# A change to a kernel

A Trainium2 kernel in raw Bass. Each change is traced through the code before it is run; then its result is given, and at the end why.

## The inputs

From the reference program:

~~~python
kernel_name = 'mk_seq_postln_d1_jaxref_r8_22b9d2'
_drawn_inputs = setup_inputs
def setup_inputs(seed: int=0):
    np.random.seed(seed)
    _w = jnp.asarray
    def _L0_attn_setup():
        import jax, jax.numpy as jnp
        import numpy as np
        B, S, E, H = (8, 128, 128, 16)
        EPS = 0.001
        key = jax.random.key(seed)
        ks = jax.random.split(key, 5)
        x = jax.random.normal(ks[0], (B, S, E), dtype=jnp.float32)
        Wq = jax.random.normal(ks[1], (E, E), dtype=jnp.float32) * 0.02
        Wk = jax.random.normal(ks[2], (E, E), dtype=jnp.float32) * 0.02
        Wv = jax.random.normal(ks[3], (E, E), dtype=jnp.float32) * 0.02
        rel_table = jax.random.normal(ks[4], (2 * S - 1, H), dtype=jnp.float32) * 0.02
        gamma = jnp.ones((E,), dtype=jnp.float32)
        beta = jnp.zeros((E,), dtype=jnp.float32)
        return {'x': x, 'Wq': Wq, 'Wk': Wk, 'Wv': Wv, 'rel_table': rel_table, 'gamma': gamma, 'beta': beta}
    _L0_attn_in = _L0_attn_setup()
    def _L0_ffn_setup():
        import jax, jax.numpy as jnp
        import numpy as np
        TOP_K = 4
        key = jax.random.key(seed)
        ks = jax.random.split(key, 5)
        B, T, D = (2, 128, 128)
        P, PD = (32, 32)
        return {'x': jax.random.normal(ks[0], (B, T, D), dtype=jnp.float32), 'hasher_w': jax.random.normal(ks[1], (PD, D), dtype=jnp.float32) * 0.03, 'keys': jax.random.normal(ks[2], (P, PD), dtype=jnp.float32) * 0.1, 'values_down': jax.random.normal(ks[3], (P, D, PD), dtype=jnp.float32) * 0.01, 'values_up': jax.random.normal(ks[4], (P, PD, D), dtype=jnp.float32) * 0.01, 'scale': jnp.full((1,), 0.1, dtype=jnp.float32)}
    _L0_ffn_in = _L0_ffn_setup()
    _d = {'L0_attn_x': _L0_attn_in['x'], 'L0_attn_Wq': _L0_attn_in['Wq'], 'L0_attn_Wk': _L0_attn_in['Wk'], 'L0_attn_Wv': _L0_attn_in['Wv'], 'L0_attn_rel_table': _L0_attn_in['rel_table'], 'L0_attn_gamma': _L0_attn_in['gamma'], 'L0_attn_beta': _L0_attn_in['beta'], 'L0_ffn_hasher_w': _L0_ffn_in['hasher_w'], 'L0_ffn_keys': _L0_ffn_in['keys'], 'L0_ffn_values_down': _L0_ffn_in['values_down'], 'L0_ffn_values_up': _L0_ffn_in['values_up'], 'L0_ffn_scale': _L0_ffn_in['scale']}
    _x0 = _d['L0_attn_x']
    _d['L0_attn_x'] = jax.random.normal(jax.random.fold_in(jax.random.key(seed), 1), (4, 512, 128), dtype=_x0.dtype)
    del _x0
    return _d
def setup_inputs(seed=0):
    import zlib
    import numpy as np
    out = dict(_drawn_inputs(seed))
    spreads = {'L0_attn_gamma': (1.0, 0.2), 'L0_attn_beta': (0.0, 0.1)}
    factors = {'L0_attn_Wq': 8.0,
     'L0_attn_Wk': 8.0,
     'L0_ffn_hasher_w': 42.005,
     'L0_ffn_keys': 41.407,
     'L0_ffn_values_down': 44.173,
     'L0_ffn_values_up': 40.714}
    for name, (base, spread) in spreads.items():
        noise = np.random.default_rng([zlib.crc32(name.encode()), seed]).standard_normal(out[name].shape)
        drawn = base * np.exp(spread * noise) if base else spread * noise
        out[name] = jnp.asarray(drawn.astype(out[name].dtype))
    for name, factor in factors.items():
        out[name] = (out[name] * factor).astype(out[name].dtype)
    return out
~~~

## The kernel

This version passes the check below. Parts that the changes do not touch are left out, as marked.

~~~python
import concourse.bass as bass
from concourse import mybir
from contextlib import ExitStack
def bass_postln_attention_product_key_ffn(nc, x, w_q, w_k, w_v, rel_table, gamma, beta,
                                          hasher_w, keys, values_down, values_up, ffn_scale, out):
    F32, BF16 = mybir.dt.float32, mybir.dt.bfloat16
    ALU, ACT, AX = mybir.AluOpType, mybir.ActivationFunctionType, mybir.AxisListType
    B, S, E = x.shape
    H = rel_table.shape[1]
    D = E // H
    P = 128
    C = S // P
    J = 4
    G = H // J
    U = G * C
    NE, PD = keys.shape
    NJ = P // PD
    FJ = NE // NJ
    PAIRS, HALF_TILE = G // 2, 16
    TOPK = 4
    PARTS = 3
    TERMS = PARTS * PARTS * D
    SHIFT_ROW = 96
    SCORE_SCALE = float(E) ** -0.5
# ... lines 25 to 30 left out
    EPS_ATTENTION, EPS_LN = 1e-3, 1e-5
# ... lines 32 to 38 left out
    with ctx:
# ... lines 40 to 43 left out
        def sem(name):
            return ctx.enter_context(nc.semaphore(name))
        ident, ident_bf = sb("ident", [P, P]), sb("ident_bf", [P, P], BF16)
        minus_half, zeros = sb("minus_half", [P, C]), sb("zeros", [P, NE])
        wq_sb, wk_sb, wv_sb = sb("wq_sb", [P, E]), sb("wk_sb", [P, E]), sb("wv_sb", [P, E])
        gamma_sb, beta_sb = sb("gamma_sb", [P, E]), sb("beta_sb", [P, E])
        hasher_sb, keys_sb, keys_t = sb("hasher_sb", [PD, E]), sb("keys_sb", [NE, PD]), sb("keys_t", [PD, NE])
        sim_w = sb("sim_w", [P, NE])
        down_sb = sb("down_sb", [P, NE, PD])
        up_sb = sb("up_sb", [P, FJ, E])
        scale_sb, half_scale = sb("scale_sb", [P, 1]), sb("half_scale", [P, 1])
        rel_win = sb("rel_win", [P, NWIN // P, P])
        rel_t = sb("rel_t", [P, NWIN])
        x_sb = sb("x_sb", [P, B, C, E])
# ... lines 58 to 62 left out
        q_stack, k_stack = sb("q_stack", [P, H, S], BF16), sb("k_stack", [P, H, S], BF16)
# ... lines 64 to 67 left out
        probs = sb("probs", [P, 2, J, S])
        o_sb = sb("o_sb", [P, S])
        rsum = sb("rsum", [P, C, J, 2])
        attn = sb("attn", [P, C, E])
        bias_t = sb("bias_t", [P, 2, S])
        bias_v = sb("bias_v", [P, C, H, B, D])
        z = sb("z", [P, C, E])
        stats, mv = sb("stats", [P, C, 6]), sb("mv", [P, C, 2])
        late_stats, late_mv = sb("late_stats", [P, C, 6]), sb("late_mv", [P, C, 2])
        late_veps, late_rstd = sb("late_veps", [P, C]), sb("late_rstd", [P, C])
        veps, rstd = sb("veps", [P, C]), sb("rstd", [P, C])
        x1, x1_t = sb("x1", [P, C, E]), sb("x1_t", [P, S])
        sim, top = sb("sim", [P, C, NE]), sb("top", [P, C, 8])
        sdiff, sexp = sb("sdiff", [P, C, NE]), sb("sexp", [P, C, NE])
        above, ties, rank = sb("above", [P, C, NE]), sb("ties", [P, C, NE]), sb("rank", [P, C, NE])
        keep, mask, wexp = sb("keep", [P, C, NE]), sb("mask", [P, C, NE]), sb("wexp", [P, C, NE])
        n_above, wsum, winv, wscale = sb("n_above", [P, C]), sb("wsum", [P, C]), sb("winv", [P, C]), sb("wscale", [P, C])
        w_tok, w_res = sb("w_tok", [P, C, NE]), sb("w_res", [P, C, NE])
# ... lines 86 to 88 left out
        tanh_sb = sb("tanh_sb", [P, 3, S])
        hid = sb("hid", [P, FJ, S])
        y, y_out = sb("y", [P, C, E]), sb("y_out", [P, C, E])
        st_ps = pb("st_ps", [P, 3, S])
        sm_ps = pb("sm_ps", [P, 2, S])
        ov_ps = pb("ov_ps", [P, S])
        mi_ps = pb("mi_ps", [P, S])
        si_ps = pb("si_ps", [P, S])
        stack_dram = nc.dram_tensor("stack_dram", [B, 2, H, D * PARTS * PARTS, S], BF16, kind="Internal").ap()
# ... lines 98 to 114 left out
        scores_ready, probs_ready, pv_done = sem("scores_ready"), sem("probs_ready"), sem("pv_done")
        sm_ready, max_ready = sem("sm_ready"), sem("max_ready")
        shift_chain, shift_split = sem("shift_chain"), sem("shift_split")
        v_ready, o_copied, rsum_ready = sem("v_ready"), sem("o_copied"), sem("rsum_ready")
        xb_ready = sem("xb_ready")
        misc_ready, misc_done, hidden_made = sem("misc_ready"), sem("misc_done"), sem("hidden_made")
        side_ready, side_done = sem("side_ready"), sem("side_done")
        dve_step, pool_step, act_step = sem("dve_step"), sem("pool_step"), sem("act_step")
# ... lines 123 to 128 stand in the diff
            if t == 0 and u < C:
                return [divmod(k, C) for k in range(EARLY + u * (C + 1), EARLY + (u + 1) * (C + 1))]
            return [(u + LEAD, c) for c in range(C) if more or u + LEAD < U]
        JOBS = {0: (["up0", "up1"], ["o1"]), 1: (["up2", "up3"], []), 2: (["shift1", "up4"], ["up5"]),
                3: (["up6"], ["up7"]), 4: ([], []), 5: ([], ["x1t"]),
                6: (["shift2", "sim"], ["down0"]), 7: ([], ["down1"]), 8: ([], ["o0", "down2"]),
                9: (["shift3"], ["down3"]), 10: ([], ["wt", "down4"]), 11: (["w0"], ["down5", "w1"]),
# ... lines 136 to 141 stand in the diff
        def is_misc(n):
            return n[:2] != "up" and n not in SIDE
        def is_kept(n):
            return is_misc(n) and n[:4] != "down"
        def is_side(n):
            return n in SIDE
        FIRST, SECOND, EVERY, LAST_ONE, TAIL = ((True, False, True, False), (True, True, True, False), (True,) * 4,
                                                (True, True, False, True), (False, True, False, True))
        KINDS = [FIRST, SECOND] + [EVERY] * (B - 3) + [LAST_ONE, TAIL]
        def here(n, attention, experts, more, late):
            if n in SPREAD and not attention:
# ... lines 153 to 159 stand in the diff
            before = 0 if counted is is_side else 1
            before += sum(counted(n) for kind in KINDS[:t] for n in jobs_of(kind))
            if t == B + 1:
                return before + 1
            names = jobs_of(KINDS[t])
            return before + sum(counted(n) for n in names[:names.index(name) + 1])
        def shift_job(t, g, counted):
            if g:
# ... lines 168 to 181 stand in the diff
            return next(n for n in range(1, 5) if score_bank((k - n) % (U * J)) == score_bank(k))
        DVE_STEPS = ["astats", "amv", "bstats", "bmv", "top", "above", "ties", "n_above", "rank", "keep", "mask",
                     "wexp", "wsum", "winv", "wscale", "w"]
        LATE_STEPS = ["cstats", "cmv"]
        POOL_STEPS = ["bias", "aeps", "acentre", "apow", "ascale", "gamma", "resid", "beps", "bcentre", "bpow",
                      "bscale", "sdiff"]
        LATE_POOL = ["ceps", "ccentre", "cpow"]
        ACT_STEPS = ["tanh0", "tanh1", "sexp"] + [f"tanh{j}" for j in range(2, FJ)]
# ... lines 190 to 203 stand in the diff
            return [(st_ps[:, 0, :], st_ps[:, 2, :]), (st_ps[:, 1, :], st_ps[:, 0, :])][(g - CG) % 2]
        def split_count(b, a):
            return 2 * (b - 1) + a + 1
        def is0(t):
            return t == 0
# ... lines 209 to 216 stand in the diff
            def load_slice(t, g):
                if not is0(t):
                    sp.wait_ge(scores_ready, (t - 1) * (J * U) + J * C * (g + 1))
# ... lines 220 to 289 left out
            def store(f):
                sp.wait_ge(y_made, f + 1)
# ... lines 292 to 299 stand in the diff
                n, m = t * G + g, neg_max[:, g % 2, :]
                pool.wait_ge(max_ready, n * (J * C) + J * C)
                if not (is0(t) and g == 0):
                    pool.wait_ge(misc_ready, shift_job(t, g - 1, is_misc) if g else shift_job(t - 1, G - 1, is_misc))
# ... lines 304 to 319 left out
            def norm(f, k, eps, dst, src, centre=True):
                made, done = (late_step, late_pool) if k == "c" else (dve_step, pool_step)
                m, v, scale = (late_mv, late_veps, late_rstd) if k == "c" else (mv, veps, rstd)
                pool.wait_ge(made, dve_at(f, k + "mv"))
                apart(pool)
                nc.gpsimd.tensor_scalar(v[:], m[:, :, 1], eps, None, ALU.add).then_inc(done, 1)
                if centre:
                    nc.gpsimd.tensor_tensor(dst, src, m[:, :, 0:1].to_broadcast([P, C, E]), ALU.subtract) \
                        .then_inc(done, 1)
                pool.wait_ge(done, pool_at(f, k + "eps"))
                nc.gpsimd.tensor_tensor(scale[:], v[:], minus_half[:], ALU.pow).then_inc(done, 1)
                if centre:
                    pool.wait_ge(done, pool_at(f, k + "pow"))
                    return nc.gpsimd.tensor_tensor(dst, dst, scale[:].unsqueeze(2).to_broadcast([P, C, E]), ALU.mult)
            def weigh(f, t, j):
                pool.wait_ge(hidden_made, hidden_count(f, j))
                if t < B:
                    pool.wait_ge(side_done, job(t, f"w{j}", is_side))
                else:
                    pool.wait_ge(tail_copied, TAIL_POOL.index(j) + 1)
                nc.gpsimd.tensor_tensor(hid[:, j], hid[:, j], w_rows[:, j], ALU.mult).then_inc(weighed, 1)
            def split_weights(f):
                pool.wait_ge(dve_step, dve_at(f, "w"))
                if f:
                    pool.wait_ge(side_ready, job(f, "wt", is_side))
                    apart(pool)
                nc.gpsimd.tensor_copy(w_parts[:, :, 0, :], w_tok[:]).then_inc(w_chain, 1)
                pool.wait_ge(w_chain, f * 3 + 1)
                nc.gpsimd.tensor_sub(w_res[:], w_tok[:], w_parts[:, :, 0, :]).then_inc(w_chain, 1)
                pool.wait_ge(w_chain, f * 3 + 2)
                nc.gpsimd.tensor_copy(w_parts[:, :, 1, :], w_res[:]).then_inc(w_chain, 1)
                pool.wait_ge(w_chain, f * 3 + 3)
                nc.gpsimd.tensor_sub(w_parts[:, :, 2, :], w_res[:], w_parts[:, :, 1, :]).then_inc(w_split, 1)
# ... lines 353 to 399 left out
            def round_(t, attention, experts, more, late):
# ... lines 401 to 403 left out
                if experts and attention:
                    pool.wait_ge(misc_done, job(t, f"o{PAIRS - 1}", is_kept))
                    nc.gpsimd.tensor_tensor(z[:].rearrange("p c (h d) -> p c h d", d=D),
                                            attn[:].rearrange("p c (h d) -> p c h d", d=D),
# ... lines 408 to 418 stand in the diff
                                            ALU.mult).then_inc(pool_step, 1)
                    pool.wait_ge(pool_step, pool_at(f, "gamma"))
                    nc.gpsimd.tensor_tensor(z[:], z[:], x_sb[:, f], ALU.add).then_inc(pool_step, 1)
                    if late:
                        pool.wait_ge(side_done, job(t, f"up{FJ - 1}", is_side))
                    norm(f, "b", EPS_LN, x1[:], z[:]).then_inc(pool_step, 1)
# ... lines 425 to 430 left out
                if experts:
                    pool.wait_ge(dve_step, dve_at(f, "top"))
                    nc.gpsimd.tensor_tensor(sdiff[:], sim[:], top[:, :, 0:1].to_broadcast([P, C, NE]),
                                            ALU.subtract).then_inc(pool_step, 1)
                if attention:
                    if more:
                        fetch_values(t + 1, 1)
# ... lines 438 to 444 stand in the diff
                        fetch_values(t + 1, 2)
                        split_shift(t + 1, 0)
                    if experts:
                        for j in range(FJ // 2, FJ):
                            weigh(f, t, j)
            def late_norm(f):
# ... lines 451 to 457 stand in the diff
                return nc.scalar.activation(dst, src, ACT.Copy, scale=scale)
            def middle_parts(b):
                for a in range(2):
                    act.wait_ge(*((last_resid, a + 1) if b == B - 1 else (resid_made, 2 * b + a + 1)))
                    copy(parts[:, b, a, 1, :], resid[:, b % 2, a]).then_inc(mid_made if b else first_mid, 1)
# ... lines 463 to 534 left out
            def expert_copy(t, name):
# ... lines 536 to 547 left out
                elif name in SPREAD:
                    j = int(name[1:])
                    act.wait_ge(side_ready, job(t, name, is_side))
                    if t > 1:
                        act.wait_ge(weighed, hidden_count(f - 1, j))
                    copy(w_rows[:, j], si_ps[:]).then_inc(side_done, 1)
# ... lines 554 to 560 stand in the diff
                        if name.startswith("shift") and here(name, attention, experts, more, late):
                            shift_copy(*((t, int(name[5:])) if name != "shift0" else (t + 1, 0)))
# ... lines 563 to 565 left out
                for u in range(U):
# ... lines 567 to 575 left out
                    if u == 8 and experts:
                        act.wait_ge(pool_step, pool_at(t - 1, "sdiff"))
                        nc.scalar.activation(sexp[:], sdiff[:], ACT.Exp).then_inc(act_step, 1)
                    if attention:
# ... lines 580 to 588 stand in the diff
            def resids(b):
                for a in range(2):
# ... lines 591 to 612 left out
            def attend(t, n, in_round):
                name = f"o{n}"
                if is_side(name):
                    dve.wait_ge(side_ready, job(in_round, name, is_side))
                else:
                    dve.wait_ge(misc_ready, job(in_round, name, is_misc))
                bank, done = (si_ps, side_done) if is_side(name) else (mi_ps, misc_done)
                o = bank[:].rearrange("p (c j k w) -> p c j k w", c=C, j=J, k=2)
                nc.vector.reciprocal(rsum[:], o[:, :, :, :, D]).then_inc(rsum_ready, 1)
                dve.wait_ge(rsum_ready, t * PAIRS + n + 1)
                for k in range(2):
                    g = 2 * n + k
                    i = nc.vector.tensor_tensor(attn[:, :, g * J * D:(g + 1) * J * D].rearrange("p c (j d) -> p c j d", d=D),
# ... lines 626 to 631 stand in the diff
                into, _, done = norm_buffers(k)
                for c in chunks:
                    i = nc.vector.bn_stats(into[:, c, :], src[:, c, :])
                if c == C - 1:
                    i.then_inc(done, 1)
            def mv_of(f, k):
                of, into, done = norm_buffers(k)
                dve.wait_ge(done, dve_at(f, k + "stats"))
                apart(dve)
                for c in range(C):
                    i = nc.vector.bn_aggr(into[:, c, :], of[:, c, :])
                i.then_inc(done, 1)
            def after(f, name):
                dve.wait_ge(dve_step, dve_at(f, name))
            def step(i):
                i.then_inc(dve_step, 1)
            def flat(a):
# ... lines 649 to 692 stand in the diff
                elif at == (2, 0):
# ... lines 694 to 696 left out
                elif at == ((3, 1) if late else (4, 2)):
                    dve.wait_ge(pool_step, pool_at(f, "resid"))
                    stats_of(f, "b", z, FIRST_HALF)
                elif at == ((3, 2) if late else (4, 3)):
# ... lines 701 to 707 stand in the diff
                        i = nc.vector.max(top[:, c, :], sim[:, c, :])
                    step(i)
                elif at == (7, 1):
                    after(f, "top")
                    fourth = top[:, :, TOPK - 1:TOPK].to_broadcast([P, C, NE])
# ... lines 713 to 743 left out
                elif at == (9, 3):
# ... lines 745 to 754 stand in the diff
                nc.vector.scalar_tensor_tensor(out=flat(y), in0=flat(x1), scalar=2.0, in1=si_ps[:],
                                               op0=ALU.mult, op1=ALU.add).then_inc(side_done, 1)
            def late_stats_of(f, in_round, chunks=range(C)):
                dve.wait_ge(side_done, job(in_round, f"up{FJ - 1}", is_side))
                stats_of(f, "c", y, chunks)
            def round_(t, attention, experts, more, late):
                for u in range(U):
                    maxima = maxima_of(t, u, more) if attention else []
                    for s in range(C):
                        for pos_c in maxima[s:s + 1] if s < C - 1 else maxima[s:]:
# ... lines 765 to 770 stand in the diff
                            elif (u, s) in ((4, 1), (4, 2)):
                                late_stats_of(t - 2, t, FIRST_HALF if s == 1 else SECOND_HALF)
                            elif (u, s) == (4, 3):
                                mv_of(t - 2, "c")
# ... lines 775 to 792 stand in the diff
        @block.tensor
        def _(pe):
# ... lines 795 to 841 left out
            def values(t, u):
                n, g, kc = t * U + u, u // C, u % C
                if kc == 0:
# ... lines 845 to 852 stand in the diff
                i.then_inc(pv_done, 1)
            def turn(dst, src, idn):
                return nc.tensor.transpose(dst, src, idn)
            def up(f, j, in_round):
                if j == 0:
# ... lines 858 to 873 stand in the diff
                    up(t - 2, int(name[2:]), t)
                    return
                bank, ready = (si_ps, side_ready) if is_side(name) else (mi_ps, misc_ready)
                if is_side(name):
# ... lines 878 to 894 stand in the diff
                    for c in range(C):
                        i = turn(bank[:, c * P:(c + 1) * P], o_sb[:, c * P:(c + 1) * P], ident[:])
                elif name.startswith("shift"):
                    g = int(name[5:])
# ... lines 899 to 909 stand in the diff
                    for c in range(C):
# ... lines 911 to 918 left out
                elif name in SPREAD:
                    pe.wait_ge(side_done, job(t, "wt", is_side))
                    i = spread_weights(bank[:, :], int(name[1:]))
                else:
# ... lines 923 to 929 stand in the diff
                return nc.tensor.matmul(bank, spread[:, j].rearrange("r n p -> r (n p)"), w_t[:], start=True, stop=True)
# ... lines 931 to 989 left out
            def round_(t, attention, experts, more, late):
                kind = (attention, experts, more, late)
                def jobs(half):
                    for name in half:
                        if here(name, *kind):
# ... lines 995 to 1002 stand in the diff
                            maximum_scores(t, *pos_c)
# ... lines 1004 to 1018 left out
                    score(3)
# ... lines 1020 to 1033 stand in the diff
    import numpy as np
    import concourse.bacc as bacc
# ... lines 1036 to 1042 left out
        args.append(nc.dram_tensor(name, a.shape, _mybir.dt.from_np(a.dtype), kind="ExternalInput").ap())
# ... lines 1044 to 1047 left out
~~~

## The check

Each version is built for the chip and then run in the instruction-level simulator with its race detector on. The run must end, and the outputs must be finite and agree with the reference within bounds. A version can fail by a data race, a semaphore race, a deadlock, NaN or inf, wrong values, a read of memory that it has not written, or a refusal by the build. The simulator fills memory that was never written with NaN and refuses most reads of bytes that still belong to an earlier tile.

## Change 1, to the kernel above

~~~diff
--- before.py
+++ after.py
@@ -123,6 +123,8 @@
         spread_made, w_split, w_chain = sem("spread_made"), sem("w_split"), sem("w_chain")
         tail_spread, tail_copied = sem("tail_spread"), sem("tail_copied")
         tail_made, late_step, late_pool = sem("tail_made"), sem("late_step"), sem("late_pool")
+        tail_down, tail_normed = sem("tail_down"), sem("tail_normed")
+        tail_up, tail_y, half_made = sem("tail_up"), sem("tail_y"), sem("half_made")
         weighed, tail_weighed = sem("weighed"), sem("tail_weighed")
         y_made, y_stored = sem("y_made"), sem("y_stored")
         def maxima_of(t, u, more):
@@ -136,6 +138,7 @@
                 12: (["w2"], ["down6", "w3"]), 13: (["w4"], ["down7", "w5"]), 14: (["shift0", "w6"], []),
                 15: ([], ["w7"])}
         SHORT_JOBS = {**JOBS, 5: ([], []), 6: (["x1t", "shift2"], ["sim", "down0"])}
+        TAIL_JOBS = {0: (["o1"], [f"up{j}" for j in range(FJ)]), 5: ([], ["x1t"]), 6: (["sim"], []), 11: ([], ["wt"])}
         OWN = ("shift0", "shift1", "shift2", "shift3", "o0")
         SPREAD = tuple(f"w{j}" for j in range(FJ))
         SIDE = ("x1t", "sim", "o0", "wt", f"up{FJ - 1}") + SPREAD
@@ -153,7 +156,7 @@
                 return False
             return (late if n[:2] == "up" else attention if n in OWN else experts) and (more or n != "shift0")
         def jobs_at(kind, u):
-            return (SHORT_JOBS if kind == SECOND else JOBS).get(u, ([], []))
+            return (SHORT_JOBS if kind == SECOND else TAIL_JOBS if kind == TAIL else JOBS).get(u, ([], []))
         def jobs_of(kind):
             return [n for u in range(U) for half in jobs_at(kind, u) for n in half if here(n, *kind)]
         def job(t, name, counted):
@@ -168,14 +171,20 @@
                 return job(t, f"shift{g}", counted)
             return 1 if is0(t) else job(t - 1, "shift0", counted)
         FIRST_HALF, SECOND_HALF = range(C // 2), range(C // 2, C)
-        TAIL_VECTOR = [j for j in range(FJ) if j % 3 != 2]
-        TAIL_POOL = [j for j in range(FJ) if j % 3 == 2]
+        TAIL_VECTOR, TAIL_POOL = [0, 1, 3, 4, 6, 7], [2, 5]
+        TAIL_DOWN = [0, 1, 2, 3, 7, 4, 5, 6]
+        CHUNKED = 3
         def hidden_count(f, j):
-            return f * FJ + (j + 1)
-        def down_bank(t, j):
-            return st_ps[:, j % 3, :] if t == B else mi_ps[:, :]
+            return f * FJ + (TAIL_DOWN.index(j) if f == B - 1 else j) + 1
+        def tail_down_bank(j):
+            return sm_ps[:, j // 4, :] if j % 4 == 3 else st_ps[:, j % 4, :]
+        def tail_tanh(j):
+            return probs[:, j // J, j % J, :]
+        def tail_y_bank(c, width=S // 2):
+            first = c % 2 * P
+            return (si_ps[:, first:first + width] if c < C // 2 else st_ps[:, 0, first:first + width])
         def tail_bank(j):
-            return [ov_ps[:, :], sm_ps[:, 0, :], sm_ps[:, 1, :], mi_ps[:, :]][j % 4]
+            return [ov_ps[:, :], mi_ps[:, :], sm_ps[:, 0, :], sm_ps[:, 1, :]][j % 4]
         def score_bank(k):
             return 1 if k == U * J - 1 else k % 3
         def scores_since(k):
@@ -190,14 +199,16 @@
         def dve_at(f, name):
             names = LATE_STEPS if name in LATE_STEPS else DVE_STEPS
             return f * len(names) + (names.index(name) + 1)
-        POOL_TAIL, LATE_POOL_TAIL = ["aeps", "apow", "beps", "bpow", "sdiff"], ["ceps", "cpow"]
+        POOL_TAIL, LATE_POOL_TAIL = ["aeps", "apow", "beps", "bpow"], ["ceps", "cpow"]
         def pool_at(f, name):
-            tail = f == B - 1
             if name in LATE_POOL:
-                return f * len(LATE_POOL) + ((LATE_POOL_TAIL if tail else LATE_POOL).index(name) + 1)
-            return f * len(POOL_STEPS) + ((POOL_TAIL if tail else POOL_STEPS).index(name) + 1)
+                if f < B - 2:
+                    return f * len(LATE_POOL) + (LATE_POOL.index(name) + 1)
+                return (B - 2) * len(LATE_POOL) + (f - (B - 2)) * len(LATE_POOL_TAIL) + (LATE_POOL_TAIL.index(name) + 1)
+            return f * len(POOL_STEPS) + ((POOL_TAIL if f == B - 1 else POOL_STEPS).index(name) + 1)
+        ACT_TAIL = ["tanh0", "sexp"] + [f"tanh{j}" for j in TAIL_DOWN[1:]]
         def act_at(f, name):
-            return f * len(ACT_STEPS) + (ACT_STEPS.index(name) + 1)
+            return f * len(ACT_STEPS) + ((ACT_TAIL if f == B - 1 else ACT_STEPS).index(name) + 1)
         def prep_banks(b):
             return [(st_ps[:, 0, :], st_ps[:, 1, :], st_ps[:, 2, :]), (ov_ps[:, :], mi_ps[:, :], si_ps[:, :])][b % 2]
         def bias_banks(g):
@@ -209,8 +220,10 @@
         def apart(engine):
             engine.sem_inc(waits_met, 1)
         def rounds(engine, round_):
-            for t, kind in enumerate(KINDS):
+            for t, kind in enumerate(KINDS[:-1]):
                 round_(t, *kind)
+        def half_of(rows, half):
+            return rows[half * (S // 2):(half + 1) * (S // 2)].rearrange("(c p) e -> p c e", p=P)
         block = ctx.enter_context(nc.Block())
         @block.sync
         def _(sp):
@@ -292,8 +305,11 @@
                 apart(sp)
                 sp.dma_start(out[f].rearrange("(c p) e -> p c e", p=P), y_out[:]).then_inc(y_stored, 16)
             rounds(sp, round_)
-            store(B - 1)
-            sp.wait_ge(y_stored, 16 * B + 1)
+            store(B - 2)
+            sp.wait_ge(y_made, B)
+            apart(sp)
+            sp.dma_start(half_of(out[B - 1], 0), y_out[:, 0:C // 2]).then_inc(y_stored, 16)
+            sp.wait_ge(y_stored, 16 * (B + 1) + 1)
         @block.gpsimd
         def _(pool):
             def split_shift(t, g):
@@ -408,11 +424,7 @@
                                             bias_v[:, :, :, f, :], ALU.add).then_inc(pool_step, 1)
                 if attention:
                     split_shift(t, 1)
-                if experts and not attention:
-                    norm(f, "a", EPS_ATTENTION, None, None, centre=False)
-                    norm(f, "b", EPS_LN, None, None, centre=False)
-                    late_norm(t - 2)
-                elif experts:
+                if experts:
                     norm(f, "a", EPS_ATTENTION, z[:], z[:]).then_inc(pool_step, 1)
                     pool.wait_ge(pool_step, pool_at(f, "ascale"))
                     nc.gpsimd.tensor_tensor(z[:], z[:], gamma_sb[:].unsqueeze(1).to_broadcast([P, C, E]),
@@ -438,7 +450,7 @@
                     split_shift(t, 3)
                 if experts:
                     split_weights(f)
-                    for j in range(FJ // 2) if attention else TAIL_POOL:
+                    for j in range(FJ // 2):
                         weigh(f, t, j)
                 if attention:
                     if more:
@@ -451,7 +463,20 @@
                 pool.wait_ge(y_stored, f * 16 + 1)
                 norm(f, "c", EPS_LN, y_out[:], y[:]).then_inc(y_made, 1)
             rounds(pool, round_)
-            norm(B - 1, "c", EPS_LN, None, None, centre=False)
+            f = B - 1
+            norm(f, "a", EPS_ATTENTION, None, None, centre=False)
+            norm(f, "b", EPS_LN, None, None, centre=False)
+            norm(f - 1, "c", EPS_LN, None, None, centre=False)
+            split_weights(f)
+            for j in TAIL_POOL:
+                weigh(f, B, j)
+            norm(f, "c", EPS_LN, None, None, centre=False)
+            pool.wait_ge(late_pool, pool_at(f, "cpow"))
+            pool.wait_ge(y_stored, f * 16 + 1)
+            for c in SECOND_HALF:
+                i = nc.gpsimd.tensor_scalar(y_out[:, c, :], y[:, c, :], late_mv[:, c, 0:1], late_rstd[:, c:c + 1],
+                                            ALU.subtract, ALU.mult)
+            i.then_inc(half_made, 1)
         @block.scalar
         def _(act):
             def copy(dst, src, scale=1.0):
@@ -554,7 +579,7 @@
                 else:
                     act.wait_ge(misc_ready, job(t, name, is_misc))
                     j = int(name[4:])
-                    nc.scalar.activation(tanh_sb[:, j % 3, :], down_bank(t, j), ACT.Tanh, scale=0.5).then_inc(act_step, 1)
+                    nc.scalar.activation(tanh_sb[:, j % 3, :], mi_ps[:], ACT.Tanh, scale=0.5).then_inc(act_step, 1)
             def round_(t, attention, experts, more, late):
                 def copies(half):
                     for name in half:
@@ -580,9 +605,30 @@
                         exp(t, u, J - 1)
                     copies(behind)
             rounds(act, round_)
+            def tail_gate(j):
+                act.wait_ge(tail_down, TAIL_DOWN.index(j) + 1)
+                nc.scalar.activation(tail_tanh(j), tail_down_bank(j), ACT.Tanh, scale=0.5).then_inc(act_step, 1)
+            act.wait_ge(pv_done, B * U)
+            act.wait_ge(side_ready, job(B - 1, "o0", is_side))
+            copy(o_sb[:], ov_ps[:]).then_inc(o_copied, 1)
+            expert_copy(B, "x1t")
+            tail_gate(0)
+            act.wait_ge(side_done, job(B, "sim", is_side))
+            nc.scalar.activation(sexp[:], sdiff[:], ACT.Exp).then_inc(act_step, 1)
+            tail_gate(1)
+            tail_gate(2)
+            tail_gate(3)
+            tail_gate(7)
+            tail_gate(4)
+            tail_gate(5)
+            expert_copy(B, "wt")
+            tail_gate(6)
             for n, j in enumerate(TAIL_POOL):
                 act.wait_ge(tail_spread, j + 1)
                 copy(w_rows[:, j], tail_bank(j)).then_inc(tail_copied, 1)
+            act.wait_ge(half_made, 1)
+            apart(act)
+            nc.scalar.dma_start(half_of(out[B - 1], 1), y_out[:, C // 2:]).then_inc(y_stored, 16)
         @block.vector
         def _(dve):
             nc.vector.memset(q_stack[64:P].bitcast(F32), 0.0).then_inc(rows_cleared, 1)
@@ -626,6 +672,13 @@
                                                 o[:, :, :, k, 0:D], rsum[:, :, :, k].unsqueeze(3).to_broadcast([P, C, J, D]),
                                                 ALU.mult)
                 i.then_inc(done, 1)
+            def add_bias(f, part):
+                heads = slice(part.start // D, part.stop // D)
+                dve.wait_ge(side_done if part.start == 0 else misc_done,
+                            job(f, "o0", is_side) if part.start == 0 else job(f + 1, f"o{PAIRS - 1}", is_kept))
+                nc.vector.tensor_tensor(z[:, :, part].rearrange("p c (h d) -> p c h d", d=D),
+                                        attn[:, :, part].rearrange("p c (h d) -> p c h d", d=D),
+                                        bias_v[:, :, heads, f, :], ALU.add).then_inc(tail_made, 1)
             def norm_buffers(k):
                 return (late_stats, late_mv, late_step) if k == "c" else (stats, mv, dve_step)
             def stats_of(f, k, src, chunks=range(C)):
@@ -649,44 +702,13 @@
                 return a[:].rearrange("p c n -> p (c n)")
             def hidden(t, j):
                 dve.wait_ge(act_step, act_at(t - 1, f"tanh{j}"))
-                nc.vector.scalar_tensor_tensor(out=hid[:, j], in0=tanh_sb[:, j % 3, :], scalar=1.0, in1=down_bank(t, j),
+                nc.vector.scalar_tensor_tensor(out=hid[:, j], in0=tanh_sb[:, j % 3, :], scalar=1.0, in1=mi_ps[:],
                                                op0=ALU.add, op1=ALU.mult).then_inc(hidden_made, 1)
-            def tail_norms(f):
-                def normed(k, dst, n):
-                    dve.wait_ge(pool_step, pool_at(f, k + "pow"))
-                    for c in range(C):
-                        i = nc.vector.tensor_scalar(dst[:, c, :], z[:, c, :], mv[:, c, 0:1], rstd[:, c:c + 1],
-                                                    ALU.subtract, ALU.mult)
-                    i.then_inc(tail_made, 1)
-                    dve.wait_ge(tail_made, n)
-                dve.wait_ge(misc_done, job(f + 1, f"o{PAIRS - 1}", is_kept))
-                nc.vector.tensor_tensor(z[:].rearrange("p c (h d) -> p c h d", d=D),
-                                        attn[:].rearrange("p c (h d) -> p c h d", d=D),
-                                        bias_v[:, :, :, f, :], ALU.add).then_inc(tail_made, 1)
-                dve.wait_ge(tail_made, 1)
-                stats_of(f, "a", z)
-                mv_of(f, "a")
-                normed("a", z, 2)
-                nc.vector.tensor_tensor(z[:], z[:], gamma_sb[:].unsqueeze(1).to_broadcast([P, C, E]),
-                                        ALU.mult).then_inc(tail_made, 1)
-                dve.wait_ge(tail_made, 3)
-                nc.vector.tensor_tensor(z[:], z[:], x_sb[:, f], ALU.add).then_inc(tail_made, 1)
-                dve.wait_ge(tail_made, 4)
-                stats_of(f, "b", z)
-                mv_of(f, "b")
-                late_y(f - 1, B)
-                late_stats_of(f - 1, B)
-                normed("b", x1, 5)
-                mv_of(f - 1, "c")
             def expert_steps(t, u, s, attention, late):
                 f = t - 1
                 at = (u, s)
                 if at == (1, 0):
                     attend(f, PAIRS - 1, t)
-                    if not attention:
-                        tail_norms(f)
-                elif at < (5, 0) and not attention:
-                    return
                 elif at == (1, 3):
                     dve.wait_ge(pool_step, pool_at(f, "bias"))
                     stats_of(f, "a", z, FIRST_HALF)
@@ -701,7 +723,7 @@
                     stats_of(f, "b", z, SECOND_HALF)
                 elif at == ((3, 3) if late else (5, 0)):
                     mv_of(f, "b")
-                elif at == ((7, 0) if attention and not late else (6, 3)):
+                elif at == ((6, 3) if late else (7, 0)):
                     dve.wait_ge(side_done, job(t, "sim", is_side))
                     apart(dve)
                     for c in range(C):
@@ -745,10 +767,7 @@
                     after(f, "wscale")
                     step(nc.vector.tensor_tensor(w_tok[:], wexp[:], wscale[:].unsqueeze(2).to_broadcast([P, C, NE]),
                                                  ALU.mult))
-                    if not attention:
-                        for j in range(3):
-                            hidden(t, j)
-                if s == 0 and 7 <= u < 7 + FJ and (attention or u >= 10):
+                if s == 0 and 7 <= u < 7 + FJ:
                     hidden(t, u - 7)
             def late_y(f, in_round):
                 dve.wait_ge(side_ready, job(in_round, f"up{FJ - 1}", is_side))
@@ -765,6 +784,8 @@
                             maximum(t, *pos_c)
                         if attention and (u, s) == (10, 1):
                             attend(t, 0, t)
+                            if not more:
+                                add_bias(t, slice(0, E // 2))
                         if late and attention:
                             if (u, s) == (4, 0):
                                 late_y(t - 2, t)
@@ -775,18 +796,112 @@
                         if experts:
                             expert_steps(t, u, s, attention, late)
             rounds(dve, round_)
-            f = B - 1
-            for j in TAIL_VECTOR:
-                dve.wait_ge(hidden_made, hidden_count(f, j))
+            def weigh(j):
+                dve.wait_ge(hidden_made, hidden_count(B - 1, j))
                 dve.wait_ge(tail_spread, j + 1)
                 nc.vector.tensor_tensor(hid[:, j], hid[:, j], tail_bank(j), ALU.mult).then_inc(tail_weighed, 1)
+            def tail_hidden(j):
+                dve.wait_ge(act_step, act_at(B - 1, f"tanh{j}"))
+                nc.vector.scalar_tensor_tensor(out=hid[:, j], in0=tail_tanh(j), scalar=1.0, in1=tail_down_bank(j),
+                                               op0=ALU.add, op1=ALU.mult).then_inc(hidden_made, 1)
+            f = B - 1
+            attend(f, PAIRS - 1, B)
+            add_bias(f, slice(E // 2, E))
+            dve.wait_ge(tail_made, 2)
+            stats_of(f, "a", z)
+            mv_of(f, "a")
+            dve.wait_ge(dve_step, dve_at(f, "amv"))
+            for c in range(C):
+                i = nc.vector.scalar_tensor_tensor(out=z[:, c, :], in0=z[:, c, :], scalar=mv[:, c, 0:1], in1=gamma_sb[:],
+                                                   op0=ALU.subtract, op1=ALU.mult)
+            i.then_inc(tail_made, 1)
+            dve.wait_ge(tail_made, 3)
+            dve.wait_ge(pool_step, pool_at(f, "apow"))
+            for c in range(C):
+                i = nc.vector.scalar_tensor_tensor(out=z[:, c, :], in0=z[:, c, :], scalar=rstd[:, c:c + 1],
+                                                   in1=x_sb[:, f, c, :], op0=ALU.mult, op1=ALU.add)
+            i.then_inc(tail_made, 1)
+            dve.wait_ge(tail_made, 4)
+            stats_of(f, "b", z)
+            mv_of(f, "b")
+            late_y(f - 1, B)
+            late_stats_of(f - 1, B)
+            dve.wait_ge(pool_step, pool_at(f, "bpow"))
+            for c in range(C):
+                nc.vector.tensor_scalar(x1[:, c, :], z[:, c, :], mv[:, c, 0:1], rstd[:, c:c + 1],
+                                        ALU.subtract, ALU.mult).then_inc(tail_normed, 1)
+            mv_of(f - 1, "c")
+            dve.wait_ge(side_ready, job(B, "sim", is_side))
+            found = si_ps[:, 0:C * NE].rearrange("p (c n) -> p c n", c=C)
+            for c in range(C):
+                i = nc.vector.max(top[:, c, :], found[:, c, :])
+            step(i)
+            after(f, "top")
+            fourth = top[:, :, TOPK - 1:TOPK].to_broadcast([P, C, NE])
+            step(nc.vector.tensor_tensor(above[:], found, fourth, ALU.is_gt))
+            step(nc.vector.tensor_tensor(ties[:], found, fourth, ALU.is_equal))
+            nc.vector.tensor_tensor(sdiff[:], found, top[:, :, 0:1].to_broadcast([P, C, NE]), ALU.subtract)                 .then_inc(side_done, 1)
+            after(f, "above")
+            step(nc.vector.tensor_reduce(n_above[:], above[:], AX.X, ALU.add))
+            after(f, "n_above")
+            for c in range(C):
+                i = nc.vector.tensor_tensor_scan(rank[:, c, :], ties[:, c, :], zeros[:], n_above[:, c:c + 1],
+                                                 ALU.add, ALU.add)
+            step(i)
+            after(f, "rank")
+            step(nc.vector.scalar_tensor_tensor(out=flat(keep), in0=flat(rank), scalar=float(TOPK),
+                                                in1=flat(ties), op0=ALU.is_le, op1=ALU.mult))
+            after(f, "keep")
+            step(nc.vector.tensor_tensor(mask[:], keep[:], above[:], ALU.add))
+            after(f, "mask")
+            dve.wait_ge(act_step, act_at(f, "sexp"))
+            step(nc.vector.tensor_tensor(wexp[:], sexp[:], mask[:], ALU.mult))
+            after(f, "wexp")
+            step(nc.vector.tensor_reduce(wsum[:], wexp[:], AX.X, ALU.add))
+            after(f, "wsum")
+            step(nc.vector.reciprocal(winv[:], wsum[:]))
+            after(f, "winv")
+            step(nc.vector.tensor_scalar(wscale[:], winv[:], half_scale[:, 0:1], None, ALU.mult))
+            after(f, "wscale")
+            step(nc.vector.tensor_tensor(w_tok[:], wexp[:], wscale[:].unsqueeze(2).to_broadcast([P, C, NE]), ALU.mult))
+            tail_hidden(0)
+            tail_hidden(1)
+            tail_hidden(2)
+            tail_hidden(3)
+            tail_hidden(7)
+            tail_hidden(4)
+            weigh(0)
+            tail_hidden(5)
+            weigh(1)
+            tail_hidden(6)
+            weigh(3)
+            weigh(4)
+            weigh(6)
+            weigh(7)
+            dve.wait_ge(late_pool, pool_at(f - 1, "cpow"))
+            dve.wait_ge(y_stored, (f - 1) * 16 + 1)
+            for c in range(C):
+                i = nc.vector.tensor_scalar(y_out[:, c, :], y[:, c, :], late_mv[:, c, 0:1], late_rstd[:, c:c + 1],
+                                            ALU.subtract, ALU.mult)
+            i.then_inc(y_made, 1)
             dve.wait_ge(y_made, B - 1)
-            late_y(f, B + 1)
-            late_stats_of(f, B + 1)
-            mv_of(f, "c")
+            for half, chunks in enumerate((FIRST_HALF, SECOND_HALF)):
+                dve.wait_ge(tail_up, half + 1)
+                part = slice(half * (C // 2), (half + 1) * (C // 2))
+                nc.vector.scalar_tensor_tensor(out=y[:, part].rearrange("p c e -> p (c e)"),
+                                               in0=x1[:, part].rearrange("p c e -> p (c e)"), scalar=2.0,
+                                               in1=tail_y_bank(part.start), op0=ALU.mult, op1=ALU.add).then_inc(tail_y, 1)
+                dve.wait_ge(tail_y, 2 * half + 1)
+                for c in chunks:
+                    i = nc.vector.bn_stats(late_stats[:, c, :], y[:, c, :])
+                i.then_inc(tail_y, 1)
+                dve.wait_ge(tail_y, 2 * half + 2)
+                for c in chunks:
+                    i = nc.vector.bn_aggr(late_mv[:, c, :], late_stats[:, c, :])
+            i.then_inc(late_step, 2)
             dve.wait_ge(late_pool, pool_at(f, "cpow"))
             dve.wait_ge(y_stored, f * 16 + 1)
-            for c in range(C):
+            for c in FIRST_HALF:
                 i = nc.vector.tensor_scalar(y_out[:, c, :], y[:, c, :], late_mv[:, c, 0:1], late_rstd[:, c:c + 1],
                                             ALU.subtract, ALU.mult)
             i.then_inc(y_made, 1)
@@ -845,8 +960,12 @@
                     pe.wait_ge(v_ready, t * G + g + 1)
                     if g % 2 == 0 and not (is0(t) and g == 0):
                         pe.wait_ge(o_copied, t * PAIRS + g // 2)
-                pe.wait_ge(probs_ready, J * n + J)
+                last = n == B * U - 1
+                if not last:
+                    pe.wait_ge(probs_ready, J * n + J)
                 for j in range(J):
+                    if last:
+                        pe.wait_ge(probs_ready, J * n + j + 1)
                     i = nc.tensor.matmul(ov_ps[j * TILE:(j + 1) * TILE, :], v_cur[:, kc, g * J + j, :],
                                          probs[:, u % 2, j, :], start=(g % 2 == 0 and kc == 0),
                                          stop=(g % 2 == 1 and kc == C - 1))
@@ -858,16 +977,24 @@
                     count = job(in_round, f"up{FJ - 1}", is_side) - 1
                     if count > 0:
                         pe.wait_ge(side_done, count)
-                if f == B - 1:
-                    pe.wait_ge(*((tail_weighed, TAIL_VECTOR.index(j) + 1) if j in TAIL_VECTOR else
-                                 (weighed, f * FJ + TAIL_POOL.index(j) + 1)))
-                else:
-                    pe.wait_ge(weighed, hidden_count(f, j))
+                pe.wait_ge(weighed, hidden_count(f, j))
                 for c in range(C):
                     i = nc.tensor.matmul(si_ps[:, c * P:(c + 1) * P], hid[:, j, c * P:(c + 1) * P], up_sb[:, j, :],
                                          start=(j == 0 and c == 0), stop=(j == FJ - 1), skip_group_check=True)
                 if j == FJ - 1:
                     i.then_inc(side_ready, 1)
+            def tail_up_part(j, c):
+                return nc.tensor.matmul(tail_y_bank(c, P), hid[:, j, c * P:(c + 1) * P], up_sb[:, j, :],
+                                        start=(j == 0 and c % 2 == 0), stop=(j == FJ - 1), skip_group_check=True)
+            def tail_up_ready(j):
+                if j in TAIL_VECTOR:
+                    pe.wait_ge(tail_weighed, TAIL_VECTOR.index(j) + 1)
+                else:
+                    pe.wait_ge(weighed, (B - 1) * FJ + TAIL_POOL.index(j) + 1)
+            def tail_product(j):
+                tail_up_ready(j)
+                for c in range(C):
+                    tail_up_part(j, c)
             def misc(t, name, kind):
                 f = t - 1
                 if name.startswith("up"):
@@ -878,17 +1005,13 @@
                     count = job(t, name, is_side) - 1
                     if count > 0:
                         pe.wait_ge(side_done, count)
-                elif not (name.startswith("down") and down_bank(t, 0) is not mi_ps and t == B):
+                else:
                     count = job(t, name, is_kept)
                     pe.wait_ge(misc_done, count - 1 if is_kept(name) else count)
                     names = [n for n in jobs_of(kind) if is_misc(n)]
                     last = names[names.index(name) - 1] if names[0] != name else name
                     if last != name and last.startswith("down"):
                         pe.wait_ge(hidden_made, hidden_count(f, int(last[4:])))
-                    elif last == name and t == B:
-                        pe.wait_ge(hidden_made, hidden_count(f - 1, FJ - 1))
-                elif int(name[4:]) >= 3:
-                    pe.wait_ge(hidden_made, hidden_count(f, int(name[4:]) - 3))
                 if name.startswith("o"):
                     n = int(name[1:])
                     pe.wait_ge(o_copied, (f if n == PAIRS - 1 else t) * PAIRS + n + 1)
@@ -899,11 +1022,11 @@
                     pe.wait_ge(shift_split, (t + 1 if g == 0 else t) * G + g + 1)
                     i = turn(mi_bf[:, 0:P], shift_parts[:].rearrange("p i n -> p (i n)"), ident_bf[:])
                 elif name == "x1t":
-                    if kind[0]:
+                    if t < B:
                         pe.wait_ge(pool_step, pool_at(f, "bscale"))
-                    else:
-                        pe.wait_ge(tail_made, 5)
                     for c in range(C):
+                        if t == B:
+                            pe.wait_ge(tail_normed, c + 1)
                         i = turn(bank[:, c * P:(c + 1) * P], x1[:, c, :], ident[:])
                 elif name == "sim":
                     pe.wait_ge(side_done, job(t, "x1t", is_side))
@@ -923,7 +1046,7 @@
                     j = int(name[4:])
                     if j == 0:
                         pe.wait_ge(experts_loaded, 32)
-                    i = nc.tensor.matmul(down_bank(t, j), down_sb[:, j * NJ:(j + 1) * NJ, :], x1_t[:],
+                    i = nc.tensor.matmul(mi_ps[:], down_sb[:, j * NJ:(j + 1) * NJ, :], x1_t[:],
                                          start=True, stop=True)
                 i.then_inc(ready, 1)
             def spread_weights(bank, j):
@@ -995,8 +1118,6 @@
                             misc(t, name, kind)
                 for u in range(U):
                     before, behind = jobs_at(kind, u)
-                    if not attention and u == 0:
-                        before, behind = behind, before
                     todo = maxima_of(t, u, more) if attention else []
                     def maxima(k):
                         for pos_c in todo[k:k + 1] if k < C - 1 else todo[k:]:
@@ -1020,14 +1141,65 @@
                     maxima(3)
                     jobs(behind)
             rounds(pe, round_)
+            def keep_running(bank, n):
+                for _ in range(n):
+                    nc.tensor.matmul(bank, ident_bf[:], k_stack[:, 0, :], start=True, stop=True)
+            def tail_spreading(j):
+                spread_weights(tail_bank(j), j).then_inc(tail_spread, 1)
+            def tail_first_layer(j):
+                nc.tensor.matmul(tail_down_bank(j), down_sb[:, j * NJ:(j + 1) * NJ, :], x1_t[:],
+                                 start=True, stop=True).then_inc(tail_down, 1)
+            f = B - 1
+            values(f, U - 1)
+            pe.wait_ge(hidden_made, hidden_count(f - 1, FJ - 1))
+            pe.wait_ge(o_copied, B * PAIRS)
+            for c in range(C):
+                i = turn(mi_ps[:, c * P:(c + 1) * P], o_sb[:, c * P:(c + 1) * P], ident[:])
+            i.then_inc(misc_ready, 1)
+            for j in range(FJ):
+                up(f - 1, j, B)
+            keep_running(st_ps[:, 0, :], 8)
+            misc(B, "x1t", TAIL)
+            keep_running(st_ps[:, 0, :], 3)
+            misc(B, "sim", TAIL)
+            tail_first_layer(0)
+            tail_first_layer(1)
+            tail_first_layer(2)
+            tail_first_layer(3)
+            tail_first_layer(7)
+            keep_running(ov_ps[:, :], 20)
+            pe.wait_ge(hidden_made, hidden_count(f, 0))
+            tail_first_layer(4)
+            keep_running(ov_ps[:, :], 1)
+            pe.wait_ge(hidden_made, hidden_count(f, 1))
+            tail_first_layer(5)
+            misc(B, "wt", TAIL)
+            pe.wait_ge(hidden_made, hidden_count(f, 2))
+            tail_first_layer(6)
             pe.wait_ge(side_done, job(B, "wt", is_side))
-            for j in range(FJ):
-                if j >= 4:
-                    pe.wait_ge(*((tail_weighed, TAIL_VECTOR.index(j - 4) + 1) if j - 4 in TAIL_VECTOR else
-                                 (tail_copied, TAIL_POOL.index(j - 4) + 1)))
-                spread_weights(tail_bank(j), j).then_inc(tail_spread, 1)
-            for j in range(FJ):
-                up(B - 1, j, B + 1)
+            tail_spreading(0)
+            tail_spreading(1)
+            pe.wait_ge(hidden_made, hidden_count(f, 3))
+            tail_spreading(2)
+            pe.wait_ge(hidden_made, hidden_count(f, 7))
+            tail_spreading(3)
+            tail_product(0)
+            tail_spreading(4)
+            tail_product(1)
+            tail_spreading(5)
+            tail_product(2)
+            pe.wait_ge(tail_copied, 1)
+            tail_spreading(6)
+            tail_product(3)
+            tail_spreading(7)
+            tail_product(4)
+            for j in range(FJ - CHUNKED, FJ):
+                tail_up_ready(j)
+            for chunks in (FIRST_HALF, SECOND_HALF):
+                for j in range(FJ - CHUNKED, FJ):
+                    for c in chunks:
+                        i = tail_up_part(j, c)
+                i.then_inc(tail_up, 1)
 _INS = ["L0_attn_x", "L0_attn_Wq", "L0_attn_Wk", "L0_attn_Wv", "L0_attn_rel_table", "L0_attn_gamma", "L0_attn_beta",
         "L0_ffn_hasher_w", "L0_ffn_keys", "L0_ffn_values_down", "L0_ffn_values_up", "L0_ffn_scale"]
 def kernel(**inputs):
~~~

### Trace

1. Hunks in order.
- New sems: `tail_down`, `tail_normed`, `tail_up`, `tail_y`, `half_made`.
- `TAIL_JOBS` and `jobs_at` set the round B=4 order.
- `TAIL_DOWN`, `hidden_count`, the tail bank helpers; `tail_tanh` in `probs`.
- `POOL_TAIL`, `LATE_POOL_TAIL`, `ACT_TAIL` renumber counts.
- `rounds` stops after t=3.
- SP: `store(B-2)`, half store, final count.
- Pool: straight-line tail and second-half `y_out`.
- Act: tail gates, `w_rows` copies, half store.
- DVE: `add_bias` in round 3, straight-line tail.
- PE: per-j waits in `values`, chunked x1t, the tail with `keep_running`.

2. Sizes: B=4, C=4, U=16, J=4, FJ=8, PAIRS=2. KINDS has five entries, so the tail is t=4, f=3. TAIL names are o1, up0..up7, x1t, sim, wt. Side order is up7, x1t, sim, wt; the only misc name is o1.

3. Does each side count get one increment? up7: `late_y(f - 1, B)` increments `side_done`. x1t: `expert_copy(B, "x1t")`. sim: the DVE `sdiff` subtraction now increments `side_done`. wt: `expert_copy(B, "wt")`. PE's `misc` waits count-1 each time, so increments from DVE and Act alternate in a fixed order. The reads of `found` by max, above and ties precede sdiff on DVE, which the Trainium skill's PSUM page calls strict FIFO, so wt may overwrite `si_ps`.

4. DVE counts. Tail order is astats, amv, bstats, bmv, top, above, ties, n_above, rank, keep, mask, wexp, wsum, winv, wscale, w: exactly 16 names. `after(f, "n_above")` is the 8th and covers ties, the 7th.

5. Act counts. `ACT_STEPS` has 9 names. The tail increments run tanh0, sexp, tanh1, 2, 3, 7, 4, 5, 6, matching `ACT_TAIL`; base 27 follows three expert rounds.

6. Pool counts. `pool_step` gets aeps, apow, beps, bpow. `late_pool` holds 6 after f=0,1; f=2 gives 7 and 8, f=3 gives 9 and 10. The formula 2*3+(f-2)*2+index+1 agrees. DVE gives `late_step` 5, 6 for f=2. For f=3 a single `i.then_inc(late_step, 2)` gives 8, the value `dve_at(3,"cmv")`. Is an increment of 2 legal on a compute instruction? The skill overview says compute semaphores increment by 1, while no printed builder line refuses 2. This remains a small risk.

7. Early `add_bias(t, slice(0, 64))` in round 3 at (10,1): is z for f=2 still read by Pool? DVE passed `side_done` for sim at (6,3). That follows x1t's transpose, which follows `bscale`, after Pool's last read of z. The wait on `job(f, "o0", is_side)` covers attn. `bias_v` producers are left out; Pool already reads that all-batch buffer from round 1. The second half increments `tail_made` to 2, and the next two z updates give 3 and 4.

8. Numerics: z becomes (z-mean)*gamma, then times rstd plus x, the same formula as removed. In-place updates wait 3 and 4. `bpow` follows Pool's wait on bmv, so mv is complete before x1. The x1 write comes after `late_y(2)` has read the old x1.

9. PE start. `values(3,15)` waits J*63+j+1 up to 256; Act's exp lines are partly left out, but the old wait J*n+J counts four per step. mi_ps: `hidden_made` 24 covers down7's readers. `o_copied` 8 covers the Act copy, which itself waits `pv_done` 64 and o0. `keep_running(st_ps[:, 0, :], 8)` comes after all the exps, so no reader of bank 0 remains. It reads `k_stack[:, 0, :]`, [128,512] bf16, with `ident_bf`; output is 512 fp32, one bank. The memset of k_stack's spare rows is not printed; results are overwritten by start=True and unread anyway.

10. Gate slots. Banks: 0,1,2 use st 0,1,2; 3 uses sm0; 7 uses sm1; 4,5,6 reuse st 0,1,2 after `hidden_count(f,0)`=25, 26, 27. DVE's hidden order is 0,1,2,3,7,4,5,6, the same as `TAIL_DOWN`. `tail_tanh` writes all eight probs slots only after `pv_done` 64, so PE no longer reads them. `hid` is free since `late_y` waited up7.

11. Can it deadlock? PE issues down 0,1,2,3,7, then waits hidden 25. DVE makes it after w, which needs sexp; Act issues sexp before gate 1 and after gate 0, whose product is out. PE down4, down5, then wt needs Pool's split after w. Act does gates 4, 5, wt, 6. PE down6 needs hidden 27, before which DVE needs only tanh2. Spreads 0,1, then 2 after hidden 3 and 3 after hidden 7. DVE weigh(0) then follows hidden 4. No cycle.

12. Product 0 starts `st_ps[:, 0]` at c=2: is down4 still there? `tail_weighed` 1 comes from weigh(0), issued after tail_hidden(4) on DVE. Both readers are finished. `si_ps` was freed by `side_done` for wt. Each bank is started once, at c=0 and c=2; c=1 and c=3 find cleared bits and overwrite. This is the page's disjoint-column idiom.

13. Spread bank reuse: spread4 (ov) after product0; spread5 (mi) after product1; spread6 (sm0) after `tail_copied` 1, whose copy read sm0; spread7 (sm1) after product3's `tail_weighed` 3. DVE weighs 0,1,3,4,6,7, as TAIL_VECTOR counts. Pool weigh(2) waits hidden 27 and copied 1; weigh(5) waits 31 and copied 2. PE expects `weighed` 25 and 26. Overwriting w_rows[2] is safe because PE saw `weighed` for f=2 before spreading.

14. Last three: PE waits all of 5,6,7, then writes c=0,1 in si and signals; c=2,3 go in st bank 0. DVE reads si while PE writes st, different banks. `tail_y` runs 1 to 4. late_mv for f=2 was last read by DVE's y_out pass and Pool's ceps, both past.

15. Stores. y_made: Pool 1, 2; DVE 3, 4. SP stores f=2 at 3, half 0 at 4. Both writers of f=3 wait `y_stored` 49. Could a half store fill an earlier store's count? Act's DMA follows Pool's own wait on 49, and SP's follows DVE's, so neither contributes below 50. The total is 5*16+1=81, the final wait. Pool writes chunks 2,3 and DVE 0,1; reads of late_rstd follow `late_pool` 10.

16. Capacity: no new SBUF or PSUM buffers. GpSimd's new tensor_scalar touches SBUF only, with two fp32 [P,1] scalars. x1t and wt copy internals are left out, yet their call order is unchanged.

17. Weighing: no ordering or count fault appears. The riskiest access is product 0 into st bank 0, closed by weigh(0) standing after tail_hidden(4). Residual doubts are the increment of 2 and the left-out lines. The forecast is a pass.

Verdict before the run: it passes the check (chance of passing: 77 in 100).

### Result

The version passed the check.

## Why change 1 passed

A near version failed with a data race:

~~~text
PsumBankConflict: PSUM bank conflict (core 0): DVE READ(si_ps) and the earlier PE WRITE(si_ps) both use PSUM bank 7, partitions 0-31, and nothing orders them: the earlier instruction is PE instruction #1178 and engine DVE is only synchronized with PE instructions through #1169.
Prior Instruction I-4634 :  PE Matmult out=[dt.float32@si_ps_set+384:[[512, 128], [1, 128]]] in=[dt.float32@up_sb_set+896:[[1024, 128], [1, 128]], dt.float32@hid_set+3968:[[4096, 128], [1, 128]]] start_tensor_calc=False stop_tensor_calc=True tile_size=(128, 128) tile_position=(0, 0)  update:S[tail_up]++1
[cut]
~~~

From that version to this one (the hunks that bear on the fault; one other is left out):

~~~diff
--- before.py
+++ after.py
@@ -181,4 +181,7 @@
         def tail_tanh(j):
             return probs[:, j // J, j % J, :]
+        def tail_y_bank(c, width=S // 2):
+            first = c % 2 * P
+            return (si_ps[:, first:first + width] if c < C // 2 else st_ps[:, 0, first:first + width])
         def tail_bank(j):
             return [ov_ps[:, :], mi_ps[:, :], sm_ps[:, 0, :], sm_ps[:, 1, :]][j % 4]
@@ -883,13 +886,17 @@
             i.then_inc(y_made, 1)
             dve.wait_ge(y_made, B - 1)
-            for c in range(C):
-                dve.wait_ge(tail_up, c + 1)
-                nc.vector.scalar_tensor_tensor(out=y[:, c, :], in0=x1[:, c, :], scalar=2.0,
-                                               in1=si_ps[:, c * P:(c + 1) * P], op0=ALU.mult, op1=ALU.add).then_inc(tail_y, 1)
-                dve.wait_ge(tail_y, 2 * c + 1)
-                i = nc.vector.bn_stats(late_stats[:, c, :], y[:, c, :])
+            for half, chunks in enumerate((FIRST_HALF, SECOND_HALF)):
+                dve.wait_ge(tail_up, half + 1)
+                part = slice(half * (C // 2), (half + 1) * (C // 2))
+                nc.vector.scalar_tensor_tensor(out=y[:, part].rearrange("p c e -> p (c e)"),
+                                               in0=x1[:, part].rearrange("p c e -> p (c e)"), scalar=2.0,
+                                               in1=tail_y_bank(part.start), op0=ALU.mult, op1=ALU.add).then_inc(tail_y, 1)
+                dve.wait_ge(tail_y, 2 * half + 1)
+                for c in chunks:
+                    i = nc.vector.bn_stats(late_stats[:, c, :], y[:, c, :])
                 i.then_inc(tail_y, 1)
-                dve.wait_ge(tail_y, 2 * c + 2)
-                i = nc.vector.bn_aggr(late_mv[:, c, :], late_stats[:, c, :])
+                dve.wait_ge(tail_y, 2 * half + 2)
+                for c in chunks:
+                    i = nc.vector.bn_aggr(late_mv[:, c, :], late_stats[:, c, :])
             i.then_inc(late_step, 2)
             dve.wait_ge(late_pool, pool_at(f, "cpow"))
@@ -976,7 +980,11 @@
                 pe.wait_ge(weighed, hidden_count(f, j))
                 for c in range(C):
-                    i = up_part(f, j, c)
+                    i = nc.tensor.matmul(si_ps[:, c * P:(c + 1) * P], hid[:, j, c * P:(c + 1) * P], up_sb[:, j, :],
+                                         start=(j == 0 and c == 0), stop=(j == FJ - 1), skip_group_check=True)
                 if j == FJ - 1:
                     i.then_inc(side_ready, 1)
+            def tail_up_part(j, c):
+                return nc.tensor.matmul(tail_y_bank(c, P), hid[:, j, c * P:(c + 1) * P], up_sb[:, j, :],
+                                        start=(j == 0 and c % 2 == 0), stop=(j == FJ - 1), skip_group_check=True)
             def tail_up_ready(j):
                 if j in TAIL_VECTOR:
@@ -987,5 +995,5 @@
                 tail_up_ready(j)
                 for c in range(C):
-                    up_part(B - 1, j, c)
+                    tail_up_part(j, c)
             def misc(t, name, kind):
                 f = t - 1
@@ -1188,7 +1196,8 @@
             for j in range(FJ - CHUNKED, FJ):
                 tail_up_ready(j)
-            for c in range(C):
+            for chunks in (FIRST_HALF, SECOND_HALF):
                 for j in range(FJ - CHUNKED, FJ):
-                    i = up_part(f, j, c)
+                    for c in chunks:
+                        i = tail_up_part(j, c)
                 i.then_inc(tail_up, 1)
 _INS = ["L0_attn_x", "L0_attn_Wq", "L0_attn_Wk", "L0_attn_Wv", "L0_attn_rel_table", "L0_attn_gamma", "L0_attn_beta",
~~~

The fragile place is the last stage, where DVE reads the up-projection sums while PE is still producing the rest.

PE finishes chunks 0 and 1 for products 5, 6 and 7, signals `tail_up`, and goes on with chunks 2 and 3. The line that keeps this apart is `return (si_ps[:, first:first + width] if c < C // 2 else st_ps[:, 0, first:first + width])`. DVE's first read is of `si_ps`, while PE's remaining writes go to `st_ps[:, 0]`. The second wait, `tail_up` at 2, covers those.

The near version kept all four chunks in `si_ps` and signalled per chunk. Its message names the read of `si_ps` and PE instruction #1178, writing `si_ps_set+384` from `hid_set+3968`: 7·512+384, product 7, chunk 3. DVE was synchronized through #1169, nine PE instructions earlier, which fits three later chunks of three matmuls. The read is therefore likely the one released by `tail_up` 1.

The columns are disjoint, but the message and the Trainium skill's PSUM page both judge by bank and partitions. Bank 0 of `st_ps` is itself free by then: `weigh(0)` follows `tail_hidden(4)` on DVE, and product 0 waits for `tail_weighed`.

The trace in hindsight. The forecast was right. Step 14 decided it: PE's second half and DVE's first read use different banks, exactly what the near version lacked. Step 12 closes the companion risk, down4's readers in `st_ps[:, 0]`. Recounted: `hidden_made` 25 to 27 and 31, `late_pool` 7 to 10, `late_step` 8, `weighed` 25 and 26, `y_stored` 49 and 81 all agree with the code. Step 17 ranked product 0 as riskiest, though the near run shows the final DVE read was the sharper edge. The pass settles for the build and simulator the doubt about `i.then_inc(late_step, 2)` in step 6; the chip is not run. Steps 7, 9 and 16 rested partly on left-out lines: the `bias_v` producers, the exp waits and memset of `k_stack`, and the copy internals.

To carry over. When a matmul result is handed over in pieces so that VectorE can read early, check that the pieces TensorE still writes lie in another PSUM bank (or quadrant); disjoint columns of one bank are not enough. Then check that the extra bank's previous readers have finished before the first matmul into it.
